# A change to a kernel

A Trainium2 kernel in raw Bass. Each change is traced through the code before it is run; then its result is given, and at the end why.

## The inputs

From the reference program:

~~~python
kernel_name = 'mk_flamingo_gated_d1_seqx_r8_f0e491'
~~~

The reference program's inputs, by name, type and shape:

~~~text
x: float32 [4, 256, 256]
ctx_512: float32 [4, 256, 64]
g_xattn: float32 [1]
g_ffn: float32 [1]
L0_xattn_q_norm_w: float32 [256]
L0_xattn_k_norm_w: float32 [64]
L0_xattn_w_out: float32 [256, 256]
L0_ffn_wq: float32 [256, 2048]
L0_ffn_bq: float32 [2048]
L0_ffn_wk: float32 [256, 2048]
L0_ffn_bk: float32 [2048]
L0_ffn_wv: float32 [256, 2048]
L0_ffn_bv: float32 [2048]
L0_ffn_wo: float32 [2048, 256]
L0_ffn_bo: float32 [256]
L0_ffn_ln1_w: float32 [256]
L0_ffn_ln1_b: float32 [256]
L0_ffn_ln2_w: float32 [256]
L0_ffn_ln2_b: float32 [256]
L0_ffn_w_gate: float32 [256, 4]
L0_ffn_we1: float32 [4, 256, 256]
L0_ffn_be1: float32 [4, 256]
L0_ffn_we2: float32 [4, 256, 256]
L0_ffn_be2: float32 [4, 256]
~~~

## The kernel

This version passes the check below. Parts that the changes do not touch are left out, as marked.

~~~python
from contextlib import ExitStack
import numpy as np
import concourse.bass as bass
from concourse import mybir
F32 = mybir.dt.float32
F32R = mybir.dt.float32r
BF16 = mybir.dt.bfloat16
I32 = mybir.dt.int32
U16 = mybir.dt.uint16
ALU = mybir.AluOpType
ACT = mybir.ActivationFunctionType
AX = mybir.AxisListType
P = 128
B, S, D = 4, 256, 256
NT = B * S // P
KT = D // P
# ... lines 17 to 21 left out
H, HD = 16, 128
NP = H // 2
U = 2 * B
NU = NP * U
LEAD = 6
E, I, IT = 4, 256, 2
NE = E * IT
WE_CUT = (KT * E * I + NE * D) // NP
# ... lines 30 to 32 left out
C_ID, C_MASK, C_XCOS, C_XSIN, C_RCOSQ, C_RSINQ, C_RCOSK, C_RSINK, C_TIE = 0, 128, 384, 416, 448, 704, 960, 1216, 1472
# ... lines 34 to 37 left out
def build_kernel(nc, x, ctx_in, cst, cols, rows, bv, wqkv, wo, w_out_t, w_gate, be2, we, out):
    with ExitStack() as stack:
# ... lines 40 to 45 left out
        x_sb = sb("x_sb", [P, NT, D])
# ... lines 47 to 54 left out
        w_out_sb = sb("w_out_sb", [P, KT, D])
        w_gate_sb = sb("w_gate_sb", [P, KT, 32])
        yacc = sb("yacc", [P, NT, D])
# ... lines 58 to 61 left out
        small = sb("small", [P, 160])
        stg = sb("stg", [P, 3, KT, 256])
        stgo = sb("stgo", [P, 2, D])
# ... lines 65 to 67 left out
        wvH = sb("wvH", [P, KT, 256], F32R)
        wvL = sb("wvL", [P, KT, 256], F32R)
        woH = sb("woH", [P, 2, D], F32R)
        woL = sb("woL", [P, 2, D], F32R)
# ... lines 72 to 89 left out
        oL = o_parts[:, 1, :].rearrange("p (m r n) -> p m r n", m=2, r=2)
        weH = sb("weH", [P, 4096], F32R)
        weL = sb("weL", [P, 4096], F32R)
        stge = sb("stge", [P, WE_CUT])
        we1H = weH[:, 0:2048].rearrange("p (k n) -> p k n", k=KT)
        we1L = weL[:, 0:2048].rearrange("p (k n) -> p k n", k=KT)
        we2H = weH[:, 2048:4096].rearrange("p (e n) -> p e n", e=NE)
        we2L = weL[:, 2048:4096].rearrange("p (e n) -> p e n", e=NE)
        G = sb("G", [P, 2, 512])
# ... lines 99 to 105 stand in the diff
        qpack = q_room[:, :].bitcast(BF16).rearrange("p (x t h s d) -> p x t h s d", x=2, t=2, h=8, s=XS)
        kT = yacc[:, :, :].rearrange("p t n -> p (t n)").bitcast(BF16).rearrange("p (b g n) -> p b g n", b=B, g=XG)
        qT = qk_room[:, :, :].rearrange("p a n -> p (a n)").bitcast(BF16).rearrange("p (x t h n) -> p x t h n", x=2, t=2, h=8)
        v_slots = room[:, 0:NT * XG * VP].rearrange("p (n d) -> p n d", d=VP)
        oT = V[:, 0:2, :]
        WC = sb("WC", [P, 2, 2, P])
        WS = sb("WS", [P, 2, 2, P])
        qf, qf2, qr = G[:, 0, 0:256], G[:, 0, 256:512], G[:, 1, 0:256]
        on = sb("on", [P, 2, D])
# ... lines 115 to 122 left out
        squares = nh[:, 0, 0:64]
        hT = sm[:, :, :].rearrange("p a n -> p (a n)")[:, 0:512].rearrange("p (k n) -> p k n", k=KT)
        bank = [ps(f"bank{n}") for n in range(8)]
        S_B = bank[0:2]
        PT_B = bank[2:4]
        O_B = bank[4:6]
        ident = cst_sb[:, C_ID:C_ID + P]
        ident_bf = bf_sb[:, 0:P]
        mask_bf = bf_sb[:, P:2 * P]
        names = """d_x0 d_x1 d_x2 d_x3 d_ctx d_cst d_ident d_rope d_cols d_rows d_bv d_wout d_small d_wqkv d_wo d_we d_sw0 d_sw1 d_sw2 d_sw3 d_out
        bf_ready dve_seq pool_seq ssk_done k_scale q_table wtab_ready va_ready qn_ready q_parts qpack_ready kpack_ready q_first_pe q_first q0_part q0_late q0_ready k0_part k0_ready
        m6_pe m7_pe m6_free m7_free s_pe s_max st_pe s_exp pv_pe oT_ready o_pe o_done tanh_done
# ... lines 135 to 141 stand in the diff
        x_v = x.rearrange("b (t p) d -> p (b t) d", p=P)
        ctx_v = ctx_in.rearrange("b (t p) d -> p (b t) d", p=P)
        out_v = out.rearrange("b (t p) d -> p (b t) d", p=P)
        def piece(k):
            g, j = divmod(k, 3)
            return (g, 0, [4 * g + n for n in range(4)]) if j == 0 else (g, 1, [4 * g + 2 * (j - 1) + n for n in range(2)])
        def prob_slot(m, z):
            return probs[:, 3 * (m % 2) + z, :]
        M6, M7 = [("Q", 0, 0, 0)], [("K", 0), ("K", 1), ("K", 2)]
# ... lines 151 to 175 left out
        def unrolled_steps(step):
            for T in range(NU + 6):
                step(*divmod(T, U))
        def unit(i, j, lag):
            if not isinstance(i, int):
                return True
            return 0 <= U * i + j - lag < NU
# ... lines 183 to 188 left out
        def value_bank(j):
            return bank[2 + j % 2]
        h2T = qk_room[:, :, :].rearrange("p a n -> p (a n)").rearrange("p (k n) -> p k n", k=KT)
        second_nh = (nh, on)
        def output_bank(m):
            return bank[5 if isinstance(m, int) and m == NU // 2 - 1 else 7]
        def first_bank(n):
            return bank[n]
        def out_bank(m, hf):
            return bank[(6, 2)[m % 2] + hf]
        bank_bf = [bank[n][:, :].bitcast(BF16) for n in (6, 7)]
# ... lines 200 to 202 left out
        def _(sp):
            for b in range(B):
                sp.dma_start(x_sb[:, 2 * b:2 * b + 2, :], x_v[:, 2 * b:2 * b + 2, :]).then_inc(s[f"d_x{b}"], 16)
                if b == 0:
                    sp.dma_start(cst_sb[:, C_MASK + P:C_RCOSQ], cst[:, C_MASK + P:C_RCOSQ]).then_inc(s["d_cst"], 16)
                    sp.dma_start(cst_sb[:, C_ID:C_ID + P], cst[:, C_ID:C_ID + P]).then_inc(s["d_ident"], 16)
                    sp.wait_ge(s["d_x0"], 16)
                    sp.wait_ge(s["d_rows"], 16)
            sp.wait_ge(s["d_ctx"], 32)
            sp.dma_start(cols_sb[:, :], cols).then_inc(s["d_cols"], 16)
            sp.dma_start(cst_sb[:, C_MASK:C_MASK + P], cst[:, C_MASK:C_MASK + P]).then_inc(s["d_rope"], 16)
            sp.dma_start(cst_sb[:, C_RCOSQ:C_END], cst[:, C_RCOSQ:C_END]).then_inc(s["d_rope"], 16)
            sp.dma_start(stg[:, :, :, :], wqkv[0]).then_inc(s["d_wqkv"], 16)
            sp.dma_start(stgo[:, :, :], wo[0]).then_inc(s["d_wo"], 16)
            sp.dma_start(w_out_sb[:, :, :], w_out_t).then_inc(s["d_wout"], 16)
            sp.dma_start(stge[:, :], we[0]).then_inc(s["d_we"], 16)
            sp.wait_ge(s["gate_zero"], 1)
            sp.dma_start(w_gate_sb[:, :, 0:E], w_gate).then_inc(s["d_small"], 16)
            sp.dma_start(bv_cols[:, :], bv.rearrange("o (h d) -> d (o h)", d=HD), allow_slow_non_contiguous=True).then_inc(s["d_bv"], 16)
            sp.wait_ge(s["wv_ready"], 1)
            sp.wait_ge(s["wqk_ready"], 4)
            sp.dma_start(stg[:, :, :, :], wqkv[1]).then_inc(s["d_wqkv"], 16)
            sp.wait_ge(s["wo_ready"], 1)
            sp.dma_start(stgo[:, :, :], wo[1]).then_inc(s["d_wo"], 16)
            def swap(n, q):
                sp.wait_ge(s["chunk_sin"], n + 1)
                sp.dma_start(qk_sw[q][0:64, :], qk_t[q][64:128, :]).then_inc(s[f"d_sw{q}"], 16)
                sp.dma_start(qk_sw[q][64:128, :], qk_t[q][0:64, :]).then_inc(s[f"d_sw{q}"], 16)
            for n in range(LEAD):
                swap(n, n % 4)
            def step(i, j):
                if unit(i, j, -LEAD):
                    swap(U * i + j + LEAD, (j + LEAD) % 4)
                if unit(i, j, 1):
                    sp.wait_ge(s["b_split"], U * i + j)
                    if unit(i, j, 5):
                        sp.wait_ge(s["b_merge"], U * i + j - 4)
                    sp.dma_start_transpose(turned[:, (j - 1) % 4, :, :], halves[:, 1 - j % 2, :, :].rearrange("p h n -> p (h n)")).then_inc(s[f"d_pt{1 - j % 2}"], 16)
# ... lines 241 to 249 stand in the diff
        def _(pool):
            seq = [0]
            def link(ins):
                seq[0] += 1
                ins.then_inc(s["pool_seq"], 1)
                pool.wait_ge(s["pool_seq"], seq[0])
            pool.memset(w_gate_sb[:, :, :], 0.0).then_inc(s["gate_zero"], 1)
            link(pool.memset(room[:, 0:NT * XG * VP], 0.0))
# ... lines 258 to 260 left out
            for t in range(2):
                def table(col, heads):
                    return cst_sb[:, col + t * XD:col + (t + 1) * XD].unsqueeze(1).to_broadcast([P, heads, XD])
# ... lines 264 to 269 left out
            def q_tables(X):
                for t in range(2):
                    c = cst_sb[:, C_XCOS + t * XD:C_XCOS + (t + 1) * XD].unsqueeze(1).to_broadcast([P, 8, XD])
                    sn = cst_sb[:, C_XSIN + t * XD:C_XSIN + (t + 1) * XD].unsqueeze(1).to_broadcast([P, 8, XD])
# ... lines 274 to 279 left out
            def prep(b, X):
# ... lines 281 to 285 left out
                elif b:
# ... lines 287 to 296 left out
                link(pool.tensor_tensor(qf[:, :], qf[:, :], qf2[:, :], ALU.add))
# ... lines 298 to 301 left out
                link(pool.tensor_tensor(r, f, part[:, :, 0, :], ALU.subtract))
                link(pool.tensor_copy(part[:, :, 3, :], r))
                link(pool.tensor_tensor(r, r, part[:, :, 3, :], ALU.subtract))
                pool.tensor_copy(part[:, :, 6, :], r).then_inc(s["q_parts"], 1)
                pool.wait_ge(s["q_parts"], 2 * b + X + 1)
            def keys(b):
# ... lines 308 to 315 left out
                link(pool.tensor_tensor(kf, kf, kf2, ALU.add))
                pool.wait_ge(s["k_scale"], 1 if b == 0 else 2)
                link(pool.tensor_tensor(both(kr), both(kf), small[:, k_scale(b):k_scale(b) + 2].unsqueeze(2).to_broadcast([P, 2, 64]), ALU.mult))
                part = kpack[:, 8 * b:8 * (b + 1), :, :]
                for m in range(3):
# ... lines 321 to 326 left out
                    if m < 2:
                        link(pool.tensor_tensor(heads(kr), heads(kr), part[:, :, m, :], ALU.subtract))
# ... lines 329 to 338 left out
            cut = slice(P, 2 * P)
# ... lines 340 to 345 left out
            link(pool.tensor_tensor(first_qf[:, cut], first_qf[:, cut], first_qf2[:, cut], ALU.add))
            part = qpack[:, 0, 1, :, :, :]
            for m in range(2):
                pool.tensor_copy(part[:, :, 3 * m, :], r if m else f).then_inc(s["q0_late"], 1)
                pool.wait_ge(s["q0_late"], m + 1)
                link(pool.tensor_tensor(r, r if m else f, part[:, :, 3 * m, :], ALU.subtract))
            pool.tensor_copy(part[:, :, 6, :], r).then_inc(s["q_parts"], 1)
            q_tables(1)
            def low_qk(c, p):
# ... lines 355 to 358 left out
                pool.tensor_tensor(wqkL[:, c], stg[:, k, :, r * HD:(r + 1) * HD], wqkH[:, c].bitcast(F32),
                                   ALU.subtract).then_inc(s["wqk_ready"], 1)
            def low_v(p):
                pool.wait_ge(s["wv_half"], p + 1)
                pool.tensor_tensor(wvL[:, :, :], stg[:, W_V, :, :], wvH[:, :, :].bitcast(F32), ALU.subtract).then_inc(s["wv_ready"], 1)
            def low_o(p):
                pool.wait_ge(s["wo_half"], p + 1)
                pool.tensor_tensor(woL[:, :, :], stgo[:, :, :], woH[:, :, :].bitcast(F32), ALU.subtract).then_inc(s["wo_ready"], 1)
# ... lines 367 to 383 left out
            for c in range(4):
                r, k = divmod(c, 2)
                pool.tensor_copy(wqkH[:, c], stg[:, k, :, r * HD:(r + 1) * HD]).then_inc(s["wqk_half"], 1)
                low_qk(c, 0)
            pool.tensor_copy(wvH[:, :, :], stg[:, W_V, :, :]).then_inc(s["wv_half"], 1)
# ... lines 389 to 392 left out
            def hidden_low(b):
# ... lines 394 to 397 left out
                cut = slice(256 * b, 256 * (b + 1))
                parts = slice(0, KT if b < B - 1 else 1)
                pool.tensor_tensor(hL[:, parts, cut], hT[:, parts, :], hH[:, parts, cut].bitcast(F32), ALU.subtract).then_inc(s["h_ready"], 1)
                y = yacc[:, 2 * b:2 * b + 2, :]
                if b < B - 1:
                    pool.wait_ge(s["res_ready"], b + 1)
                else:
                    for t in range(2):
                        n = 2 * b + t
                        pool.tensor_scalar(yacc[:, n, :], x_sb[:, n, :], mv[:, n, 0:1], small[:, 116 + t:117 + t], ALU.subtract, ALU.mult).then_inc(s["res_ready"], 1)
                    pool.wait_ge(s["res_ready"], B + 1)
                pool.tensor_tensor(y, y, rows_sb[:, R_BO:R_BO + D].unsqueeze(1).to_broadcast([P, 2, D]), ALU.add).then_inc(s["yacc_init"], 1)
            def rope_add(n, sw_count, q, c, g):
# ... lines 411 to 413 left out
                pool.tensor_tensor(v, v, qk_sw[q], ALU.subtract).then_inc(s["rope_done"], 1)
# ... lines 415 to 434 left out
            def step(i, j):
# ... lines 436 to 444 left out
                if more and j < 4:
                    if i:
                        low_qk(j, i + 1)
                    elif 1 <= j < 3:
# ... lines 449 to 455 left out
                if j == 7 and not (isinstance(i, int) and i >= NP):
                    pool.wait_ge(s["we_half"], i + 1)
                    cut = bass.ds(WE_CUT * i, WE_CUT)
                    pool.tensor_tensor(weL[:, cut], stge[:, :], weH[:, cut].bitcast(F32), ALU.subtract).then_inc(s["we_ready"], 1)
# ... lines 460 to 465 left out
            def hidden_low2(b):
                pool.wait_ge(s["c_hH"], b + 1)
                cut = slice(256 * b, 256 * (b + 1))
                pool.tensor_tensor(hL[:, :, cut], h2T[:, :, cut], hH[:, :, cut].bitcast(F32), ALU.subtract).then_inc(s["c_h"], 1)
            def middle_low(n):
                pool.wait_ge(s["c_gH"], n + 1)
                pool.tensor_tensor(GL[:, (n // 2) % 2, n % 2, :], G[:, n % 2, :], GH[:, (n // 2) % 2, n % 2, :].bitcast(F32),
                                   ALU.subtract).then_inc(s["c_gL"], 1)
            hidden_low2(0)
            hidden_low2(1)
            for n in range(2 * NE):
# ... lines 477 to 480 left out
        def _(act):
            act.dma_start(rows_sb[:, 0:R_BO], rows[:, 0:R_BO].to_broadcast([P, R_BO])).then_inc(s["d_rows"], 16)
# ... lines 483 to 485 left out
            def square(t):
                if t:
                    act.wait_ge(s["ssk_done"], t)
                act.activation(squares, ctx_sb[:, t, :], ACT.Square, accum_out=small[:, 8 + t:9 + t]).then_inc(s["ssk_done"], 1)
# ... lines 490 to 492 left out
            act.activation(ident_bf, ident, ACT.Copy).then_inc(s["bf_ready"], 1)
            act.wait_ge(s["d_cst"], 16)
            act.activation(mask_bf, cst_sb[:, C_MASK + P:C_MASK + 2 * P], ACT.Copy, scale=-1.0).then_inc(s["bf_ready"], 1)
# ... lines 496 to 499 left out
            act.dma_start(rows_sb[:, R_BO:R_END], rows[:, R_BO:R_END].to_broadcast([P, R_END - R_BO])).then_inc(s["d_rows"], 16)
# ... lines 501 to 506 left out
            def o_evac(b):
                act.wait_ge(s["m6_pe"], m6["OT", b] + 1)
                act.activation(onT[:, :, :, :].rearrange("p k t n -> p (k t n)"), bank[6][:, :], ACT.Copy).then_inc(s["m6_free"], 1)
            def hidden_t(b):
                act.wait_ge(s["m7_pe"], m7["NT", b] + 1)
                act.wait_ge(s["h_ready"], b)
                for k in range(KT):
                    ins = act.activation(hT[:, k, :], bank[7][:, 256 * k:256 * (k + 1)], ACT.Identity, bias=cols_sb[:, B_L1B + k:B_L1B + k + 1],
                                         scale=cols_sb[:, B_L1W + k:B_L1W + k + 1])
                    ins.then_inc(s["hT_done"], 1)
                act.wait_ge(s["hT_done"], KT)
                act.memzero(small[:, 110:111]).then_inc(s["m7_free"], 1)
# ... lines 519 to 522 left out
            def oT_evac(m):
# ... lines 524 to 526 left out
                act.activation(oT[:, m % 2, :], bank[4][:, 0:256], ACT.Copy).then_inc(s["oT_ready"], 1)
            def x_exp(p):
# ... lines 529 to 532 left out
                act.activation(prob_slot(m, z), PT_B[p % 2][:, :], ACT.Exp).then_inc(s["s_exp"], 1)
            def pack(b, X):
                act.wait_ge(s["q_parts"], 2 * b + X + 1)
                v = qpack[:, X, :, :, :, :].rearrange("p t h s d -> p (t h) s d")
                for m, (a, e) in enumerate(((1, 3), (4, 6), (7, 8))):
                    ins = act.activation(v[:, :, a:e, :], v[:, :, 3 * m:3 * m + 1, :].to_broadcast([P, 16, e - a, XD]), ACT.Copy)
                ins.then_inc(s["qpack_ready"], 1)
            def q_slots(X, t):
                t0, t1 = (0, 2) if t is None else (t, t + 1)
                v = qpack[:, X, t0:t1, :, :, :].rearrange("p t h s d -> p (t h) s d")
                for m, (a, e) in enumerate(((1, 3), (4, 6), (7, 8))):
                    if X == 0 and t == 0:
                        act.wait_ge(s["q0_part"], m + 1)
                    elif X == 0:
                        act.wait_ge(s["q0_late" if m < 2 else "q_parts"], (1, 2, 1)[m])
                    ins = act.activation(v[:, :, a:e, :], v[:, :, 3 * m:3 * m + 1, :].to_broadcast([P, 8 * (t1 - t0), e - a, XD]), ACT.Copy)
# ... lines 549 to 563 left out
            act.activation(small[:, 96:98], rows_sb[:, R_GX:R_GX + 2], ACT.Tanh).then_inc(s["tanh_done"], 1)
# ... lines 565 to 589 left out
            def last_h_high():
                cut = slice(256 * (B - 1), 256 * B)
# ... lines 592 to 595 left out
            def v_out(m, b):
                act.wait_ge(s["v_pe"], m + 1)
                act.activation(V[:, 2 * b:2 * b + 2, :].rearrange("p t n -> p (t n)"), bank[6][:, :], ACT.Copy).then_inc(s["v_ready"], 1)
            def high_qk(i, c):
# ... lines 600 to 603 left out
                act.activation(wqkH[:, c], stg[:, k, :, r * HD:(r + 1) * HD], ACT.Copy).then_inc(s["wqk_half"], 1)
            def high_v(i):
                act.wait_ge(s["v_pe"], 4 * i + 4)
                act.activation(wvH[:, :, :], stg[:, W_V, :, :], ACT.Copy).then_inc(s["wv_half"], 1)
# ... lines 608 to 615 left out
            def step(i, j):
# ... lines 617 to 625 left out
                if unit(i, j, 0):
# ... lines 627 to 629 left out
                    for t in range(2):
                        a, e = ((0, P), (P, 3 * P))[t]
                        ins = act.activation(PR[:, q, a:e], sm[:, q, a:e], ACT.Exp, bias=nm[:, q, t:t + 1], scale=-1.0,
# ... lines 633 to 644 left out
                if more and j < 4:
                    if i if isinstance(i, int) else True:
                        high_qk(i, j)
                    elif j < 2:
# ... lines 649 to 664 left out
                if j == 6 and not (isinstance(i, int) and i >= NP - 2):
                    act.wait_ge(s["wqk_ready"], 4 * (i + 2))
                    act.wait_ge(s["wv_ready"], i + 2)
                    act.dma_start(stg[:, :, :, :], wqkv[bass.ds(i + 2, 1)].rearrange("a p w k n -> (a p) w k n")).then_inc(s["d_wqkv"], 16)
            steps(act, step, 2)
            def hidden_high2(b):
                act.wait_ge(s["c_hT"], b + 1)
                act.activation(hH[:, :, 256 * b:256 * (b + 1)], h2T[:, :, 256 * b:256 * (b + 1)], ACT.Copy).then_inc(s["c_hH"], 1)
            hidden_high2(0)
            hidden_high2(1)
            act.wait_ge(s["b_wo"], NU // 2)
            for n in range(2 * NE):
                if n in (2, 4):
                    hidden_high2(1 + n // 2)
# ... lines 679 to 686 stand in the diff
                    act.wait_ge(s["c_gL"], n - 1)
                act.activation(G[:, n % 2, :], bank[n % 2][:, :], ACT.Gelu,
                               bias=cols_sb[:, B_BE1 + m:B_BE1 + m + 1]).then_inc(s["c_gelu"], 1)
                act.wait_ge(s["c_gelu"], n + 1)
                if n >= 4:
                    act.wait_ge(s["c_exp_pe"], 2 * (n // 2 - 1))
                act.activation(GH[:, (n // 2) % 2, n % 2, :], G[:, n % 2, :], ACT.Copy).then_inc(s["c_gH"], 1)
        @block.vector
        def _(dve):
            seq = [0]
            def link(ins):
                seq[0] += 1
                ins.then_inc(s["dve_seq"], 1)
                dve.wait_ge(s["dve_seq"], seq[0])
            def rsqrt_seed(v, y, h):
                dve.tensor_scalar(y.bitcast(I32), v.bitcast(I32), -0.5, RSQRT_SEED, ALU.mult, ALU.add)
                link(dve.tensor_scalar(h, v, -0.5, None, ALU.mult))
            def rsqrt_step(h, y, t, n):
# ... lines 705 to 711 left out
                link(dve.scalar_tensor_tensor(y, t, 1.5, y, ALU.add, ALU.mult))
            SM = lambda a, n: small[:, a:a + n]
            q_scale = lambda n: 32 + n if n < 2 else 52 + n
            def spread(first, last):
                for t in range(first, last):
                    if t % 2 == 0:
                        dve.wait_ge(s[f"d_x{t // 2}"], 16)
                    ins = dve.bn_stats(bnst[:, t, :], x_sb[:, t, :])
# ... lines 720 to 726 left out
            dve.tensor_scalar(SM(16, 2), mv[:, 0:2, 1], 1.0 + EPS, EPS * EPS, ALU.mult, ALU.add)
            dve.wait_ge(s["ssk_done"], 2)
            link(dve.tensor_scalar(SM(18, 2), SM(8, 2), XD / 64, XD * EPS, ALU.mult, ALU.add))
# ... lines 730 to 732 left out
            dve.memset(small[:, 110:111], 0.0).then_inc(s["k_scale"], 1)
            def norm_q(b):
                if b >= 2:
                    dve.wait_ge(s["q_parts"], 2 * (b - 1))
                for t in range(2):
                    n = 2 * b + t
                    ins = dve.tensor_scalar(qn[:, b % 2, t, :], x_sb[:, n, :], mv[:, n, 0:1], small[:, q_scale(n):q_scale(n) + 1], ALU.subtract, ALU.mult)
# ... lines 740 to 746 left out
            cut = slice(0, P)
# ... lines 748 to 753 left out
            link(dve.tensor_tensor(first_qf[:, cut], first_qf[:, cut], first_qf2[:, cut], ALU.add))
            part = qpack[:, 0, 0, :, :, :]
            for m in range(3):
                dve.tensor_copy(part[:, :, 3 * m, :], r if m else f).then_inc(s["q0_part"], 1)
                dve.wait_ge(s["q0_part"], m + 1)
                if m < 2:
                    link(dve.tensor_tensor(r, r if m else f, part[:, :, 3 * m, :], ALU.subtract))
# ... lines 761 to 764 left out
            dve.tensor_scalar(SM(48, 6), SM(10, 6), XD / 64, XD * EPS, ALU.mult, ALU.add)
            link(dve.tensor_scalar(SM(42, 6), mv[:, 2:NT, 1], 1.0 + EPS, EPS * EPS, ALU.mult, ALU.add))
            rsqrt_seed(SM(42, 12), SM(54, 12), SM(70, 12))
            def norm_out(m):
# ... lines 769 to 772 left out
                o = bank[5][:, 0:256].rearrange("p (t h d) -> p t h d", t=2, h=4)
                r = rden[:, m % 2, :, :]
                dve.reciprocal(r.unsqueeze(3), o[:, :, :, XD:XD + 1]).then_inc(s["o_done"], 1)
                dve.wait_ge(s["o_done"], 2 * m + 1)
                ins = dve.tensor_tensor(on[:, :, 64 * g:64 * (g + 1)].rearrange("p t (h d) -> p t h d", d=XD), o[:, :, :, 0:XD],
                                        r.unsqueeze(3).to_broadcast([P, 2, 4, XD]), ALU.mult)
                ins.then_inc(s["o_done"], 1)
            def residual(b, phase):
                v, y, h, w = SM(112, 4), SM(116, 4), SM(120, 4), SM(136, 4)
                xb = x_sb[:, 2 * b:2 * b + 2, :]
                if phase == 0:
                    dve.wait_ge(s["m7_pe"], m7["PJ", b] + 1)
                    dve.wait_ge(s["tanh_done"], 1)
                    ins = dve.scalar_tensor_tensor(xb.rearrange("p t n -> p (t n)"), bank[7][:, :], small[:, 96:97],
                                                   xb.rearrange("p t n -> p (t n)"), ALU.mult, ALU.add)
                    ins.then_inc(s["m7_free"], 1)
                if phase == 1:
                    dve.wait_ge(s["m7_free"], m7["PJ", b] + 1)
                    for t in range(2):
                        ins = dve.bn_stats(bnst[:, t, :], x_sb[:, 2 * b + t, :])
# ... lines 793 to 796 left out
                if phase == 2:
                    dve.tensor_scalar(v[:, 0:2], mv[:, 2 * b:2 * b + 2, 1], EPS, None, ALU.add)
                    link(dve.tensor_scalar(v[:, 2:4], mv[:, 2 * b:2 * b + 2, 1], 1.0 + EPS, EPS * EPS, ALU.mult, ALU.add))
# ... lines 800 to 802 left out
                if phase == 5:
                    if b:
                        dve.wait_ge(s["m7_pe"], m7["NT", b - 1] + 1)
                    for t in range(2):
                        n = 2 * b + t
                        ins = dve.tensor_scalar(nh[:, t, :], x_sb[:, n, :], mv[:, n, 0:1], y[:, 2 + t:3 + t], ALU.subtract, ALU.mult)
                    ins.then_inc(s["nh_ready"], 1)
                    if b < B - 1:
                        for t in range(2):
                            n = 2 * b + t
                            ins = dve.tensor_scalar(yacc[:, n, :], x_sb[:, n, :], mv[:, n, 0:1], y[:, t:t + 1], ALU.subtract, ALU.mult)
                        ins.then_inc(s["res_ready"], 1)
            def affine(b, dst, bank_n, w, bias):
                for k in range(KT):
                    ins = dve.tensor_scalar(dst[:, k, :], bank[bank_n][:, 256 * k:256 * (k + 1)], cols_sb[:, w + k:w + k + 1],
                                            cols_sb[:, bias + k:bias + k + 1], ALU.mult, ALU.add)
                return ins
            def hidden_t(b):
# ... lines 821 to 828 left out
                dve.memset(small[:, 110:111], 0.0).then_inc(s["hT_ready"], 1)
            def x_max(p):
# ... lines 831 to 837 left out
                dve.tensor_reduce(nxm[:, m % 3, a:a + len(heads)], S_B[p % 2][:, :].rearrange("p (h n) -> p h n", h=len(heads)),
                                  AX.X, ALU.max, negate=True).then_inc(s["s_max"], 1)
            for p in range(NPX + VLAG):
# ... lines 841 to 848 left out
                if p == 2:
                    dve.memset(small[:, 110:111], 0.0).then_inc(s["k_scale"], 1)
# ... lines 851 to 862 left out
            def rope_part(out, source, c, col):
                return dve.scalar_tensor_tensor(out.rearrange("p (b t) -> p b t", b=2), source[:, :].rearrange("p (b t) -> p b t", b=2),
                                                qk_bias[:, c:c + 1], cst_sb[:, col:col + 256].unsqueeze(1).to_broadcast([P, 2, 256]),
                                                ALU.add, ALU.mult)
# ... lines 867 to 873 left out
            groups = (slice(0, 512), slice(512, 1024))
# ... lines 875 to 886 left out
            for k in range(KT):
                dve.tensor_scalar(hT[:, k, :], bank[7][:, 256 * k:256 * (k + 1)], cols_sb[:, B_L1W + k:B_L1W + k + 1],
                                  cols_sb[:, B_L1B + k:B_L1B + k + 1], ALU.mult, ALU.add).then_inc(s["hT_half" if k == 0 else "m7_free"], 1)
            dve.wait_ge(s["hH_ready"], B)
            tail = slice(256 * (B - 1), 256 * B)
            dve.tensor_tensor(hL[:, 1, tail], hT[:, 1, :], hH[:, 1, tail].bitcast(F32), ALU.subtract).then_inc(s["hL_half"], 1)
            rope(2)
            rope(3)
            def second_norm(b, phase, batches=1):
                n = 2 * batches
                v, y, h, w = SM(112, n), SM(116, n), SM(120, n), SM(136, n)
                if phase == 0:
                    dve.wait_ge(s["b_yadd"], NU // 2 - B + b + batches)
                    for t in range(n):
                        ins = dve.bn_stats(bnst[:, t, :], yacc[:, 2 * b + t, :])
# ... lines 902 to 905 left out
                if phase == 1:
                    link(dve.tensor_scalar(v, mv[:, 2 * b:2 * b + n, 1], EPS, None, ALU.add))
# ... lines 908 to 910 left out
                if phase == 5:
                    for t in range(n):
                        if b + t // 2 >= 2 and t % 2 == 0:
                            dve.wait_ge(s["c_tr"], b + t // 2 - 1)
                        ins = dve.tensor_scalar(second_nh[(b + t // 2) % 2][:, t % 2, :], yacc[:, 2 * b + t, :], mv[:, 2 * b + t, 0:1],
                                                y[:, t:t + 1], ALU.subtract, ALU.mult)
                        if t % 2:
                            ins.then_inc(s["c_nh"], 1)
            def second_t(b):
                dve.wait_ge(s["c_tr"], b + 1)
                affine(b, h2T[:, :, 256 * b:256 * (b + 1)], 4, B_L2W, B_L2B).then_inc(s["c_hT"], 1)
            def o_low(i, j):
                dve.wait_ge(s["b_oH"], U * i + j - 3)
                h = oH[:, ((j - 4) // 2) % 2, j % 2, :]
                dve.scalar_tensor_tensor(oL[:, ((j - 4) // 2) % 2, j % 2, :], value_bank(j)[:, 0:256], head_bias(j), h.bitcast(F32),
                                         ALU.add, ALU.subtract).then_inc(s["b_oL"], 1)
            def maxima(i, j):
# ... lines 928 to 931 left out
                dve.memset(small[:, 111:112], 0.0)
                dve.tensor_tensor_reduce(sm[:, q, 0:P], S_B[q][:, 0:P], cst_sb[:, C_MASK + P:C_MASK + 256], 1.0, 3e38,
                                         ALU.add, ALU.min, nm[:, q, 0:1])
                dve.tensor_tensor_reduce(sm[:, q, P:3 * P], S_B[q][:, P:3 * P], cst_sb[:, C_MASK:C_MASK + 256], 1.0, 3e38,
                                         ALU.add, ALU.min, nm[:, q, 1:2]).then_inc(s["b_max"], 1)
# ... lines 937 to 945 left out
            def step(i, j):
# ... lines 947 to 962 left out
                if j % 2 == 1 and unit(i, j, 7):
# ... lines 964 to 966 left out
                    y = yacc[:, 2 * b:2 * b + 2, :].rearrange("p t n -> p (t n)")
                    dve.tensor_tensor(y, y, output_bank(B * i + m)[:, :], ALU.add).then_inc(s["b_yadd"], 1)
# ... lines 969 to 971 left out
                if unit(i, j, 0):
                    dve.wait_ge(s["b_exp"], 2 * (T + 1))
                    dve.reciprocal(rs[:, q, :], rs[:, q, :]).then_inc(s["b_recip"], 1)
# ... lines 975 to 978 left out
                    o_low(i, j)
                for b, phase in extra.get(T, []) if isinstance(i, int) and not last else []:
                    second_t(b) if phase < 0 else second_norm(b, phase)
            steps(dve, step)
            for phase in range(6):
                second_norm(2, phase, 2)
            second_t(2)
            second_t(3)
            Gt = lambda a, n: gate[:, a:a + n]
# ... lines 988 to 993 stand in the diff
            link(dve.tensor_reduce(Gt(96, 8), V3(0), AX.X, ALU.max))
            dve.tensor_tensor(V3(32), V3(0), Gt(96, 8).unsqueeze(2).to_broadcast([P, NT, E]), ALU.subtract).then_inc(s["c_gmax"], 1)
            dve.wait_ge(s["c_gexp"], 1)
            link(dve.tensor_reduce(Gt(104, 8), V3(64), AX.X, ALU.add))
            link(dve.reciprocal(Gt(112, 8), Gt(104, 8)))
            link(dve.tensor_tensor(V3(64), V3(64), Gt(112, 8).unsqueeze(2).to_broadcast([P, NT, E]), ALU.mult))
            Q4 = lambda a: gate[:, a:a + 128].rearrange("p (t e f) -> p t e f", e=E, f=E)
            for e in range(E):
                pe_ = V3(64)[:, :, e:e + 1].to_broadcast([P, NT, E])
                dve.tensor_tensor(Q4(120)[:, :, e, :], V3(64), pe_, ALU.is_gt)
                ins = dve.tensor_tensor(Q4(248)[:, :, e, :], V3(64), pe_, ALU.is_equal)
            link(ins)
            tie = cst_sb[:, C_TIE:C_TIE + 16].unsqueeze(1).to_broadcast([P, NT, 16])
            q16 = gate[:, 248:376].rearrange("p (t f) -> p t f", t=NT)
            link(dve.tensor_tensor(q16, q16, tie, ALU.mult))
            link(dve.tensor_tensor(Gt(120, 128), Gt(120, 128), Gt(248, 128), ALU.add))
            rank = gate[:, 408:440]
            link(dve.tensor_reduce(rank, gate[:, 120:248].rearrange("p (n f) -> p n f", f=E), AX.X, ALU.add))
            first, second = gate[:, 120:152], gate[:, 152:184]
            dve.tensor_scalar(first, rank, 0.0, None, ALU.is_equal)
            link(dve.tensor_scalar(second, rank, 1.0, None, ALU.is_equal))
            dve.tensor_tensor(Gt(184, 32), first, Gt(64, 32), ALU.mult)
            link(dve.tensor_tensor(Gt(216, 32), second, Gt(64, 32), ALU.mult))
            dve.tensor_reduce(Gt(376, 8), V3(184), AX.X, ALU.add)
# ... lines 1018 to 1056 stand in the diff
            pe.wait_ge(s["d_ident"], 16)
            def k_turn(b):
                if b == 0:
                    pe.wait_ge(s["k0_ready"], 3)
                else:
                    pe.wait_ge(s["kpack_ready"], b)
                if b:
                    pe.wait_ge(s["m7_free"], m7["K", b])
                for g in range(XG):
# ... lines 1066 to 1082 left out
            def out_turn(b):
# ... lines 1084 to 1086 left out
                for k in range(KT):
                    for t in range(2):
                        ins = pe.transpose(bank[6][:, (2 * k + t) * P:(2 * k + t + 1) * P], on[:, t, k * P:(k + 1) * P], ident)
                ins.then_inc(s["m6_pe"], 1)
            def out_project(b):
# ... lines 1092 to 1096 left out
                for t in range(2):
                    for k in range(KT):
                        ins = pe.matmul(bank[7][:, 256 * t:256 * (t + 1)], onT[:, k, t, :], w_out_sb[:, k, :], start=(k == 0), stop=(k == 1))
                ins.then_inc(s["m7_pe"], 1)
            def norm_turn(b):
# ... lines 1102 to 1104 left out
                for k in range(KT):
                    for t in range(2):
                        ins = pe.transpose(bank[7][:, (2 * k + t) * P:(2 * k + t + 1) * P], nh[:, t, k * P:(k + 1) * P], ident)
# ... lines 1108 to 1123 left out
            def x_turned(p):
# ... lines 1125 to 1130 left out
                if z == 0:
                    by_head = PT_B[p % 2][:, :].rearrange("p (h n) -> p h n", h=4)
                    pe.matmul(by_head, kT[:, b, g, 0:P], qT[:, h // 8, 0, h % 8:h % 8 + 4, :], start=True, stop=False)
                    pe.matmul(by_head, mask_bf, ident_bf.unsqueeze(1).to_broadcast([P, 4, P]), start=False, stop=False)
                    for n in range(4):
                        ins = pe.matmul(by_head[:, n, :], nxm[:, m % 3, n:n + 1].to_broadcast([P, P]), ident_bf, start=False, stop=(n == 3))
                else:
# ... lines 1138 to 1142 left out
                    pe.matmul(by_keys[:, 1, :, :], mask_bf, ident_bf.unsqueeze(1).to_broadcast([P, 2, P]), start=False, stop=False)
                    for n in range(2):
                        ins = pe.matmul(by_keys[:, :, n, :], nxm[:, m % 3, 4 + first + n:5 + first + n].to_broadcast([P, P]),
                                        ident_bf.unsqueeze(1).to_broadcast([P, 2, P]), start=False, stop=(n == 1))
                ins.then_inc(s["st_pe"], 1)
            def x_values(m):
# ... lines 1149 to 1154 left out
                for kt, t in ((0, 0), (0, 1), (1, 1)):
                    for n in range(4):
                        z, c = (0, n) if t == 0 else (1 + n // 2, 2 * kt + n % 2)
                        ins = pe.matmul(bank[4][32 * n:32 * (n + 1), t * P:(t + 1) * P], v_slots[:, XG * (2 * b + kt) + g, :],
                                        prob_slot(m, z)[:, c * P:(c + 1) * P], start=(kt == 0), stop=(kt == t))
                ins.then_inc(s["pv_pe"], 1)
            def o_turn(m):
# ... lines 1162 to 1164 left out
                for t in range(2):
                    ins = pe.transpose(bank[5][:, t * P:(t + 1) * P], oT[:, m % 2, t * P:(t + 1) * P], ident)
# ... lines 1167 to 1213 left out
            def project_qk(n, q, c, g, guard):
                if guard:
                    pe.wait_ge(s["chunk_cos"], n - 1)
                cut = slice(512 * g, 512 * (g + 1))
                three(O_B[q][:, :], [((wqkH[:, c, k, :], wqkL[:, c, k, :]), (hH[:, k, cut], hL[:, k, cut])) for k in range(KT)]).then_inc(s["chunk_pe"], 1)
            def project_v(m, b, guard):
                if guard:
                    pe.wait_ge(s["v_ready"], m)
                for t in range(2):
                    cut = slice((2 * b + t) * P, (2 * b + t + 1) * P)
                    ins = three(bank[6][:, 256 * t:256 * (t + 1)], [((hH[:, k, cut], hL[:, k, cut]), (wvH[:, k, :], wvL[:, k, :])) for k in range(KT)])
                ins.then_inc(s["v_pe"], 1)
            def scores(i, j):
# ... lines 1227 to 1231 left out
                first, second, both = (slice(256 * b + x, 256 * b + y) for x, y in ((0, P), (P, 2 * P), (0, 2 * P)))
# ... lines 1233 to 1258 left out
            def step(i, j):
                T = U * i + j
                q = j % 2
                early = isinstance(i, int) and (T == 0 or T > NU - LEAD)
                if unit(i, j, 0) and not early:
                    scores(i, j)
                if isinstance(i, int) and NU - LEAD <= T < NU - 1:
# ... lines 1266 to 1284 left out
                if j % 2 == 0 and unit(i, j, 6):
# ... lines 1286 to 1288 left out
                    if not (isinstance(i, int) and (i == 0 and mo == 0 or B * i + mo == NU // 2 - 1)):
                        pe.wait_ge(s["b_yadd"], 4 * i + mo)
# ... lines 1291 to 1294 left out
            def second_turn(b):
                pe.wait_ge(s["c_nh"], b + 1)
                if b:
                    pe.wait_ge(s["c_hT"], b)
                for k in range(KT):
                    for t in range(2):
                        ins = pe.transpose(bank[4][:, (2 * k + t) * P:(2 * k + t + 1) * P], second_nh[b % 2][:, t, k * P:(k + 1) * P], ident)
                ins.then_inc(s["c_tr"], 1)
# ... lines 1303 to 1307 left out
            def middle_part(n, first, size):
                c, m = divmod(n, NE)
                cut = slice(512 * c + first, 512 * c + first + size)
                return three(bank[n % 2][:, first:first + size],
                             [((we1H[:, k, m * P:(m + 1) * P], we1L[:, k, m * P:(m + 1) * P]), (hH[:, k, cut], hL[:, k, cut])) for k in range(KT)])
            def middle(n):
                if n >= 2:
                    pe.wait_ge(s["c_gelu"], n - 1)
                if n == NE:
                    pe.wait_ge(s["c_h"], B)
                middle_part(n, 0, 512).then_inc(s["c_mid"], 1)
            def expert_out(m):
                c, e = divmod(m, E)
                pe.wait_ge(s["c_gL"], 2 * m + 2)
                if m < 2:
                    pe.wait_ge(s["b_yadd"], NU // 2)
                for hf in range(2):
                    if m >= 2:
                        pe.wait_ge(s["c_acc"], 2 * (m - 2) + hf + 1)
                    for t in range(2):
                        cut = slice((2 * hf + t) * P, (2 * hf + t + 1) * P)
# ... lines 1329 to 1334 stand in the diff
                for n in range(2):
                    ins = middle_part(n, 256 * b, 256)
                    if b:
                        ins.then_inc(s["c_mid"], 1)
            second_turn(2)
            middle(2)
            second_turn(3)
            middle(3)
            pe.wait_ge(s["c_hT"], B)
            pe.wait_ge(s["d_small"], 16)
            pe.wait_ge(s["b_yadd"], NU // 2)
            for k in range(KT):
                for b in range(B):
                    ins = pe.matmul(bank[5][32 * b:32 * (b + 1), 0:256], w_gate_sb[:, k, :], h2T[:, k, 256 * b:256 * (b + 1)],
                                    start=(k == 0), stop=(k == 1))
            ins.then_inc(s["c_logit"], 1)
            expert_out(0)
            pe.wait_ge(s["c_lgT"], 1)
            for t in range(2):
                ins = pe.transpose(bank[4][:, t * P:(t + 1) * P], nh[:, 0, t * P:(t + 1) * P], ident)
            ins.then_inc(s["c_lg_pe"], 1)
# ... lines 1356 to 1364 stand in the diff
def constants():
    f = np.float32
    c = np.zeros((P, C_END), f)
    c[:, C_ID:C_ID + P] = np.eye(P, dtype=f)
    above = np.triu(np.ones((P, P), f), 1)
    c[:, C_MASK + P:C_MASK + 256] = above * f(BIG)
    def angles(width):
        inv = f(1.0) / f(10000.0) ** (np.arange(0, width, 2, dtype=f) / f(width))
        a = np.arange(S, dtype=f)[:, None] * inv[None, :].astype(f)
# ... lines 1374 to 1379 left out
    scale = f(-1.0 / np.sqrt(HD))
    cos_t, sin_t = np.concatenate([co, co], 1).T, np.concatenate([-si, si], 1).T
    c[:, C_RCOSQ:C_RCOSQ + 256] = cos_t * scale
    c[:, C_RSINQ:C_RSINQ + 256] = sin_t * scale
    c[:, C_RCOSK:C_RCOSK + 256] = cos_t
    c[:, C_RSINK:C_RSINK + 256] = sin_t
    c[:, C_TIE:C_TIE + 16] = np.tril(np.ones((E, E), f), -1).reshape(1, 16)
    return c
def kernel(**inputs):
# ... lines 1389 to 1399 left out
    arrays = {
# ... lines 1401 to 1408 left out
        "wo": w["wo"].reshape(NP, 2, P, D).swapaxes(1, 2),
        "w_out_t": kxn(a["L0_xattn_w_out"].T, KT),
        "w_gate": kxn(w["w_gate"], KT),
        "be2": w["be2"],
        "we": np.concatenate([kxn(w["we1"].transpose(1, 0, 2).reshape(D, E * I), KT).reshape(P, -1),
                              kxn(w["we2"].reshape(E * I, D), NE).reshape(P, -1)], 1).reshape(P, NP, WE_CUT).swapaxes(0, 1),
# ... lines 1415 to 1419 left out
    args.append(nc.dram_tensor("out_y", (B, S, D), F32, kind="ExternalOutput").ap())
# ... lines 1421 to 1423 left out
~~~

## The check

Each version is built for the chip and then run in the instruction-level simulator with its race detector on. The run must end, and the outputs must be finite and agree with the reference within bounds. A version can fail by a data race, a semaphore race, a deadlock, NaN or inf, wrong values, a read of memory that it has not written, or a refusal by the build. The simulator fills memory that was never written with NaN and refuses most reads of bytes that still belong to an earlier tile.

## Change 1, to the kernel above

~~~diff
--- before.py
+++ after.py
@@ -99,7 +99,8 @@
         GH = o_parts[:, :, :].rearrange("p m (k n) -> p m k n", k=IT)
         GL = qk_parts[:, :, :].rearrange("p m (k n) -> p m k n", k=IT)
         gate = sb("gate", [P, 512])
-        be2_rows = stg[:, 0:2, :, :].rearrange("p w k n -> p (w k n)").rearrange("p (e n) -> p e n", e=E)
+        be2_raw, be2_high, be2_low, be2_parts = stg[:, 0, 0, :], stg[:, 0, 1, :], stg[:, 1, 0, :], wvH[:, 0, :]
+        gates_turned = wvL[:, 0, :]
         nh = sb("nh", [P, 2, D])
         qn = sb("qn", [P, 2, 2, D])
         kpack = V[:, :, :].rearrange("p t n -> p (t n)").bitcast(BF16).rearrange("p (n s d) -> p n s d", s=XS, d=XD)
@@ -135,7 +136,7 @@
         nh_ready res_ready hT_half hT_done hH_half hL_half yacc_init hT_ready hH_ready h_ready we_half we_ready
         wqk_ready wqk_half wqk_bias wv_ready wv_half wo_ready wo_half b_recip c_gmax c_gexp c_gdiff chunk_pe chunk_sin chunk_cos rope_done bv_ready
         b_s b_max b_exp b_norm b_split d_pt0 d_pt1 b_merge b_pv b_oH b_oL b_wo b_yadd v_pe v_ready
-        c_nh c_tr c_hT c_hH c_h gate_zero d_be c_logit c_lgT c_lg_pe c_be c_mid c_gelu c_gH c_gL c_exp_pe c_acc c_fin"""
+        c_nh c_tr c_hT c_hH c_h gate_zero d_be c_logit c_lgT c_lg_pe c_half c_pack c_pack_pe c_gT c_be c_badd c_res c_mid c_gelu c_gH c_gL c_exp_pe c_acc"""
         s = {n: sem(n) for n in names.split()}
         def wait(eng, name, value):
             eng.wait_ge(s[name], value)
@@ -241,9 +242,12 @@
             unrolled_steps(step)
             sp.wait_ge(s["wqk_ready"], 4 * NP)
             sp.wait_ge(s["wv_ready"], NP)
-            sp.dma_start(be2_rows, be2.rearrange("(o e) n -> o e n", o=1).to_broadcast([P, E, D])).then_inc(s["d_be"], 16)
+            for q in range(4):
+                for r in range(3):
+                    row = 32 * q + E * r
+                    sp.dma_start(be2_raw[row:row + E, :], be2).then_inc(s["d_be"], 16)
             for b in range(B):
-                sp.wait_ge(s["c_fin"], b + 1)
+                sp.wait_ge(s["c_acc"], 2 * (E * (b // 2) + E - 1) + b % 2 + 1)
                 sp.dma_start(out_v[:, 2 * b:2 * b + 2, :], yacc[:, 2 * b:2 * b + 2, :]).then_inc(s["d_out"], 16)
             sp.wait_ge(s["d_out"], 16 * B)
         @block.gpsimd
@@ -679,8 +683,9 @@
                 if n == 4:
                     act.wait_ge(s["c_gmax"], 1)
                     act.activation(gate[:, 64:96], gate[:, 32:64], ACT.Exp).then_inc(s["c_gexp"], 1)
+                if n == 5:
                     act.wait_ge(s["c_gdiff"], 1)
-                    act.activation(gate[:, 400:408], gate[:, 392:400], ACT.Exp).then_inc(s["c_gexp"], 1)
+                    act.activation(gate[:, 400:408], gate[:, 392:400], ACT.Tanh, scale=-0.5).then_inc(s["c_gexp"], 1)
                 c, m = divmod(n, NE)
                 act.wait_ge(s["c_mid"], n + 1)
                 if n >= 2:
@@ -988,6 +993,25 @@
             V3 = lambda a: gate[:, a:a + 32].rearrange("p (t e) -> p t e", e=E)
             dve.wait_ge(s["c_logit"], 1)
             dve.tensor_copy(nh[:, 0, :], bank[5][:, 0:256]).then_inc(s["c_lgT"], 1)
+            dve.wait_ge(s["d_be"], 16 * 12)
+            is_low, is_high = small[:, 142:143], small[:, 143:144]
+            by_quad = ident.rearrange("p (q w) -> p q w", q=4)
+            half_g, minus_half_g = small[:, 140:141], small[:, 141:142]
+            dve.tensor_scalar(half_g, small[:, 97:98], 0.5, None, ALU.mult)
+            dve.tensor_scalar(minus_half_g, small[:, 97:98], -0.5, None, ALU.mult)
+            dve.tensor_reduce(is_high, by_quad[:, :, 0:2 * E], AX.XY, ALU.add)
+            dve.tensor_reduce(is_low, by_quad[:, :, 2 * E:3 * E], AX.XY, ALU.add)
+            link(dve.tensor_copy(be2_high.bitcast(F32R), be2_raw))
+            link(dve.tensor_tensor(be2_low, be2_raw, be2_high, ALU.subtract))
+            link(dve.tensor_scalar(be2_low, be2_low, is_low, None, ALU.mult))
+            dve.scalar_tensor_tensor(be2_parts, be2_high, is_high, be2_low, ALU.mult, ALU.add).then_inc(s["c_half"], 1)
+            def residual_form(b):
+                y = yacc[:, 2 * b:2 * b + 2, :].rearrange("p t n -> p (t n)")
+                xb = x_sb[:, 2 * b:2 * b + 2, :].rearrange("p t n -> p (t n)")
+                dve.scalar_tensor_tensor(y, y, small[:, 97:98], xb, ALU.mult, ALU.add).then_inc(s["c_res"], 1)
+            dve.wait_ge(s["b_yadd"], NU // 2)
+            residual_form(0)
+            residual_form(1)
             dve.wait_ge(s["c_lg_pe"], 1)
             link(dve.tensor_copy(Gt(0, 32).rearrange("p (b t e) -> p t b e", t=2, e=E),
                                  bank[4][:, 0:256].rearrange("p (t b w) -> p t b w", t=2, b=B)[:, :, :, 0:E]))
@@ -1018,39 +1042,51 @@
             link(dve.tensor_reduce(Gt(384, 8), V3(216), AX.X, ALU.add))
             dve.tensor_tensor(Gt(392, 8), Gt(384, 8), Gt(376, 8), ALU.subtract).then_inc(s["c_gdiff"], 1)
             dve.wait_ge(s["c_gexp"], 2)
-            link(dve.tensor_scalar(Gt(248, 8), Gt(400, 8), 1.0, None, ALU.add))
-            link(dve.reciprocal(Gt(256, 8), Gt(248, 8)))
-            link(dve.tensor_tensor(Gt(264, 8), Gt(256, 8), Gt(400, 8), ALU.mult))
+            dve.tensor_scalar(Gt(256, 8), Gt(400, 8), half_g, half_g, ALU.mult, ALU.add)
+            link(dve.tensor_scalar(Gt(264, 8), Gt(400, 8), minus_half_g, half_g, ALU.mult, ALU.add))
             dve.tensor_tensor(V3(120), V3(120), Gt(256, 8).unsqueeze(2).to_broadcast([P, NT, E]), ALU.mult)
             link(dve.tensor_tensor(V3(152), V3(152), Gt(264, 8).unsqueeze(2).to_broadcast([P, NT, E]), ALU.mult))
             link(dve.tensor_tensor(Gt(0, 32), Gt(120, 32), Gt(152, 32), ALU.add))
-            dve.wait_ge(s["d_be"], 16)
-            dve.wait_ge(s["b_yadd"], NU // 2)
-            for m in range(2 * E):
+            packed = nh[:, 1, :].rearrange("p (n w) -> p n w", w=32)
+            link(dve.tensor_copy(packed[:, :, 0:E].bitcast(F32R), V3(0)))
+            dve.tensor_copy(packed[:, :, 2 * E:3 * E], packed[:, :, 0:E])
+            dve.tensor_tensor(packed[:, :, E:2 * E].bitcast(F32R), V3(0), packed[:, :, 0:E], ALU.subtract).then_inc(s["c_pack"], 1)
+            def accumulate(m):
                 c, e = divmod(m, E)
                 for hf in range(2):
                     b = 2 * c + hf
-                    if m:
+                    dve.wait_ge(s["c_exp_pe"], 2 * m + hf + 1)
+                    if e == 0:
+                        dve.wait_ge(s["c_res"], b + 1)
+                    elif e == 1:
+                        dve.wait_ge(s["c_badd"], b + 1)
+                    else:
                         dve.wait_ge(s["c_acc"], 2 * (m - 1) + hf + 1)
-                    for t in range(2):
-                        n = 2 * b + t
-                        ins = dve.scalar_tensor_tensor(yacc[:, n, :], be2_rows[:, e, :], gate[:, 4 * n + e:4 * n + e + 1], yacc[:, n, :],
-                                                       ALU.mult, ALU.add)
-                    ins.then_inc(s["c_be"], 1)
-                for hf in range(2):
-                    b = 2 * c + hf
-                    dve.wait_ge(s["c_exp_pe"], 2 * m + hf + 1)
-                    dve.wait_ge(s["c_be"], 2 * m + hf + 1)
                     for t in range(2):
                         n = 2 * b + t
                         ins = dve.scalar_tensor_tensor(yacc[:, n, :], out_bank(m, hf)[:, 256 * t:256 * (t + 1)],
                                                        gate[:, 4 * n + e:4 * n + e + 1], yacc[:, n, :], ALU.mult, ALU.add)
                     ins.then_inc(s["c_acc"], 1)
-                    if e == E - 1:
-                        dve.wait_ge(s["c_acc"], 2 * m + hf + 1)
-                        y = yacc[:, 2 * b:2 * b + 2, :].rearrange("p t n -> p (t n)")
-                        xb = x_sb[:, 2 * b:2 * b + 2, :].rearrange("p t n -> p (t n)")
-                        dve.scalar_tensor_tensor(y, y, small[:, 97:98], xb, ALU.mult, ALU.add).then_inc(s["c_fin"], 1)
+            def add_biases(c):
+                dve.wait_ge(s["c_be"], c + 1)
+                for hf in range(2):
+                    b = 2 * c + hf
+                    dve.wait_ge(s["c_acc"], 2 * E * c + hf + 1)
+                    y = yacc[:, 2 * b:2 * b + 2, :].rearrange("p t n -> p (t n)")
+                    dve.tensor_tensor(y, y, bank[4 + hf][:, :], ALU.add).then_inc(s["c_badd"], 1)
+            accumulate(0)
+            dve.wait_ge(s["c_pack_pe"], 1)
+            dve.tensor_copy(gates_turned, bank[4][:, 0:256]).then_inc(s["c_gT"], 1)
+            add_biases(0)
+            accumulate(1)
+            residual_form(2)
+            residual_form(3)
+            accumulate(2)
+            accumulate(3)
+            accumulate(4)
+            add_biases(1)
+            for m in range(5, 2 * E):
+                accumulate(m)
         @block.tensor
         def _(pe):
             pe.wait_ge(s["bf_ready"], 2)
@@ -1329,6 +1365,22 @@
                         ins = three(out_bank(m, hf)[:, 256 * t:256 * (t + 1)],
                                     [((GH[:, m % 2, k, cut], GL[:, m % 2, k, cut]), (we2H[:, 2 * e + k, :], we2L[:, 2 * e + k, :])) for k in range(IT)])
                     ins.then_inc(s["c_exp_pe"], 1)
+            def pack_turn():
+                pe.wait_ge(s["c_pack"], 1)
+                for t in range(2):
+                    ins = pe.transpose(bank[4][:, t * P:(t + 1) * P], nh[:, 1, t * P:(t + 1) * P], ident)
+                ins.then_inc(s["c_pack_pe"], 1)
+            def second_bias(c):
+                if c == 0:
+                    pe.wait_ge(s["c_gT"], 1)
+                    pe.wait_ge(s["c_half"], 1)
+                else:
+                    pe.wait_ge(s["c_badd"], 2)
+                for n in range(4):
+                    rows_ = slice(32 * n, 32 * n + 3 * E)
+                    ins = pe.matmul(bank[4 + n // 2][:, 256 * (n % 2):256 * (n % 2 + 1)], gates_turned[rows_, c * P:(c + 1) * P], be2_parts[rows_, :],
+                                    start=True, stop=True)
+                ins.then_inc(s["c_be"], 1)
             pe.wait_ge(s["we_ready"], NP)
             for b in range(2):
                 pe.wait_ge(s["c_h"], b + 1)
@@ -1356,9 +1408,15 @@
             expert_out(1)
             middle(4)
             middle(5)
+            pack_turn()
             middle(6)
-            for n in range(7, 2 * NE):
+            middle(7)
+            second_bias(0)
+            expert_out(2)
+            for n in range(8, 2 * NE):
                 middle(n)
+                if n == 11:
+                    second_bias(1)
                 if n % 2:
                     expert_out((n - 3) // 2)
             expert_out(2 * E - 1)
~~~

### Trace

1. Hunks in order.
 - Aliases: `be2_raw` = stg[:,0,0], `be2_high` = stg[:,0,1], `be2_low` = stg[:,1,0], `be2_parts` = wvH[:,0], `gates_turned` = wvL[:,0], each [128,256].
 - Names: `c_fin` goes; `c_half c_pack c_pack_pe c_gT c_badd c_res` come.
 - SP: twelve loads of `be2` into stg; output waits move to `c_acc`.
 - ACT: the second gate activation moves to n == 5 and becomes Tanh with scale -0.5.
 - DVE: split of be2, `residual_form`, new gate weights, packing in nh[:,1], new `accumulate` and `add_biases`.
 - PE: `pack_turn` on bank 4, `second_bias` on banks 4 and 5, new call order.

2. The be2 loads. `row = 32 * q + E * r` gives 0,4,8, 32,36,40, up to 96,100,104; each load moves [4,256]. They are disjoint, and add 12*16 = 192 to `d_be`. DVE waits for 192, the full count, so no partial sum is trusted. SP issues them after `wqk_ready` 32 and `wv_ready` 8. Those come from Pool's low halves, which wait for the high copies, so every stg reader is finished. Rows 12 to 31 of each quadrant keep the last wqkv layer, which is written and finite.

3. Does DVE's write of wvH or wvL meet a reader? Pool's last `low_v` is covered by `wv_ready` 8 through `d_be`. PE's last `project_v` precedes the gate matmuls, and DVE has waited for `c_logit`. The Trainium skill's tensor engine page says matmuls complete in program order, so `c_logit` covers them.

4. Masks. `by_quad` is ident as [128,4,32]. Row p has its one at w = p%32. `is_high` is 1 for w 0..7 and `is_low` for w 8..11. `be2_parts` is therefore bH, bH, bL, and 0 elsewhere. `is_low` is read two links later, `is_high` three. Columns 140 to 143 of small lie above SM(136,4) and below 160; no printed line uses them, but the left-out lines cannot be checked. small[:,97] was covered by `tanh_done` in `residual`.

5. Rounding. `be2_high.bitcast(F32R)` is written, then read as F32 after a link; the difference goes to `be2_low`, linked, masked, linked. The final op writes the F32R tensor wvH. Operands are SBUF, all on the same partitions. These are legal forms for DVE.

6. Gate weights. The old first weight is 1/(1+exp(d)) with d = second - first. With t = tanh(-d/2) this is 0.5 + 0.5t. New: Gt(256) = g/2*t + g/2, Gt(264) = -g/2*t + g/2. Both carry the factor g. The first op is not linked but the second is, and the existing pairs have the same dependency shape: in-order engine, wait on the later one. `residual_form` makes y = y*g + x, so later sums with g-scaled gates give x + g*(y + experts + biases), the old result.

7. Packing. V3(0) is [128,8,4]; `packed` is [128,8,32]. Slots are gH, gL, gH. Against bH, bH, bL this gives gH*bH + gL*bH + gH*bL. Columns 12 to 31 of each group hold old normalised hidden values, finite. Was nh[:,1] free? Its last PE reader is `second_turn(2)`, covered by `c_tr`. `c_pack` sits on the last of three ops; the copy before it is earlier on the same in-order engine.

8. `pack_turn`: block t holds tiles 4t..4t+3, so row 32*(n%4)+w, column 128t+token. Bank 4's earlier reader, the copy to Gt(0,32), is linked before `c_pack`. DVE copies bank 4 to `gates_turned` after `c_pack_pe`, and `second_bias(0)` waits for `c_gT` and `c_half`. Tile 4c+n goes to bank 4+n//2, half n%2, which is batch 2c+n//2, t = n%2. `add_biases` reads bank 4+hf for b = 2c+hf. Indices agree. Bank 5's logits were read before `c_lgT`.

9. Is `second_bias` legal? K = 12, start partitions 0, 32, 64, 96, M = 128, N = 256, one bank each, all start=True. Start positions are allowed. However n = 0 and n = 1 are different row tiles writing the same bank 4 on all four quadrants, with nothing but queue order between them; likewise n = 2 and 3 in bank 5. The skill's PSUM page says different row tiles must not write one bank at once, and that the chip reports a collision. On hardware this is a real hazard. Whether the simulator's detector looks inside one engine's in-order queue for it is not settled by the printed lines. The second start clears bits only, and neither group accumulates, so values survive in the simulator if it treats PE in order.

10. Accumulate counts. m = 0: waits `c_exp_pe` 1, 2 and `c_res` 1, 2; sets `c_acc` 1, 2. `add_biases(0)`: `c_be` 1, `c_acc` 1, 2; `c_badd` 1, 2. m = 1: `c_badd` 1, 2. m = 2: `c_acc` 3, 4. m = 4: `c_res` 3, 4. `add_biases(1)`: `c_be` 2, `c_acc` 9, 10. m = 5: `c_badd` 3, 4. m = 7: `c_acc` 13, 14. Every read-after-write on yacc has a wait. SP waits for 7, 8, 15, 16, and m = 3 and 7 give exactly those; the bias is before them in the chain.

11. Could the new order stall? PE: `expert_out(0)`, logits turned, `expert_out(1)`, `middle(4)`, `middle(5)`, `pack_turn`. `c_pack` needs `c_gexp` 2. ACT at n = 4 needs `c_gmax`, then `c_mid` 5, which PE has issued. At n = 5 it needs `c_gdiff`, which DVE reaches after `c_gexp` 1. No dependence on `pack_turn`. Next `middle(6)` and `middle(7)` need `c_gelu` 5 and 6; gelu of n = 5 needs `c_mid` 6, present.

12. `second_bias(0)` needs `c_gT`; DVE before it does `accumulate(0)`, needing `c_exp_pe` 2 and DVE's own `c_res` 2. `expert_out(2)` needs `c_acc` 1, 2, set already. At n = 9, `expert_out(3)` needs `accumulate(1)`, whose experts are done. At n = 11, `second_bias(1)` needs `c_badd` 2, present; `expert_out(4)` needs `c_acc` 5, 6, set by `accumulate(2)`. DVE's `accumulate(4)` then runs, and `add_biases(1)` finds `c_be` 2. The tail `expert_out(7)` needs `c_acc` 11, 12. No cycle. ACT's n = 8 needs `c_exp_pe` 6, from `expert_out(2)` ahead of `middle(8)`.

13. Is yacc touched early by `residual_form(0)`? It waits for `b_yadd` 32, and `second_norm` is earlier on DVE. x_sb is only read.

14. Weighing. Values, counts, waits and aliases close. The riskiest access is the pair of row-tiled writes to bank 4 in `second_bias`; only PE queue order closes it, and the printed lines do not settle whether the detector accepts that. The riskiest alias, wvH, closes with `dve.wait_ge(s["c_logit"], 1)`. The forecast leans to a pass, with a bank conflict as the chief alternative.

Verdict before the run: it passes the check (chance of passing: 62 in 100).

### Result

The version failed with a data race.

~~~text
PsumBankConflict: PSUM bank conflict (core 0): PE WRITE(bank4) and the earlier PE WRITE(bank4) both use PSUM bank 4, partitions 0-31, and nothing orders them: the earlier instruction is PE instruction #2489 and engine PE is only synchronized with PE instructions through #2476. PSUM collision: two Tensor Engine matmuls from different row tiles (stationary operands at SBUF partitions 0 and 32, tiling mode 32x128) write the same PSUM bank quadrant (partitions 0-127 and 0-127) without ordering. The PE array runs different row tiles of one tiling mode concurrently; on trn2 this is NRT error 1004 (PSUM_COLLISION) at 4 or more fp32 columns per matmul and silently wrong sums at 1-2 columns.
Prior Instruction I-5775 :  PE Matmult wait:S[c_half]>=1 out=[dt.float32@bank4_set:[[512, 128], [1, 256]]] in=[dt.float32r@wvH_set:[[512, 12], [1, 256]], dt.float32r@wvL_set:[[512, 12], [1, 128]]] start_tensor_calc=True stop_tensor_calc=True tile_size=(32, 128) tile_position=(0, 0) 
Current Instruction I-5776 :  PE Matmult out=[dt.float32@bank4_set+256:[[512, 128], [1, 256]]] in=[dt.float32r@wvH_set+16384:[[512, 12], [1, 256]], dt.float32r@wvL_set+16384:[[512, 12], [1, 128]]] start_tensor_calc=True stop_tensor_calc=True tile_size=(32, 128) tile_position=(32, 0) 
~~~

## Trying a fix

Step 9 found it: `second_bias` I-5775 and I-5776 are n = 0 and n = 1, stationary partitions 0 and 32, both in bank 4; n = 2, 3 repeat it in bank 5. Each second write needs a completion wait: banks 0 to 3, 6 and 7 serve `middle_part` and `out_bank`.

~~~diff
--- before.py
+++ after.py
@@ -1069,5 +1069,5 @@
                     ins.then_inc(s["c_acc"], 1)
             def add_biases(c):
-                dve.wait_ge(s["c_be"], c + 1)
+                dve.wait_ge(s["c_be"], 4 * (c + 1))
                 for hf in range(2):
                     b = 2 * c + hf
@@ -1379,7 +1379,9 @@
                 for n in range(4):
                     rows_ = slice(32 * n, 32 * n + 3 * E)
+                    if n % 2:
+                        pe.wait_ge(s["c_be"], 4 * c + n)
                     ins = pe.matmul(bank[4 + n // 2][:, 256 * (n % 2):256 * (n % 2 + 1)], gates_turned[rows_, c * P:(c + 1) * P], be2_parts[rows_, :],
                                     start=True, stop=True)
-                ins.then_inc(s["c_be"], 1)
+                    ins.then_inc(s["c_be"], 1)
             pe.wait_ge(s["we_ready"], NP)
             for b in range(2):
~~~

Each matmul now raises `c_be`, and n = 1 and n = 3 wait for 4c + 1 and 4c + 3, so the earlier write to their bank has completed. Those counts come from matmuls already issued, so PE cannot stall. `add_biases` needs 4 and 8; the second call's increments follow `c_badd` 2, after DVE's first wait. The remaining risk is a later fault in `accumulate` or the output path that this stop hid, but their counts close. Chance of passing: 86 in 100.

The patched version passed the check.

The run confirms that the waits on `c_be` before n = 1 and n = 3 satisfy the detector and that outputs and counts agree; the patched version was not run on a chip. The patch cures the fault, in banks 4 and 5 and for both values of c. Of the four matmuls of one call only n = 1 and n = 2 can still overlap; `second_bias` keeps its place in the call order. No other printed place shows the slip.

## Why change 1 failed

The deciding rule is the one on the Trainium skill's PSUM page: different row tiles may not access one bank at the same time, and software must order them. Queue order is not enough, since the array runs different row tiles concurrently. The page reports error 1004 at 4 or more columns, so a chip is harmed too. Before the change no matmul added be2: DVE did, from `be2_rows`.

The trace in hindsight. Step 9 found the pair, the bank and the rule, and called it "a real hazard". It then left open whether the detector "looks inside one engine's in-order queue", and step 14 said "only PE queue order closes it". Queue order does not close it, so this should have been ranked a certain fault: `second_bias` issues each pair back to back in every schedule. The remark that values survive the second start answers a different question, because the collision does not depend on accumulation.

The closest older code, the gate matmuls into `bank[5][32 * b:32 * (b + 1), 0:256]`, contracts all 128 partitions and varies only the column tile, so it gave no cover. Among the other recounts that decide the case, step 2 (192 for `d_be`) and step 10 (7, 8, 15 and 16 for the output waits, 9 and 10 for `add_biases(1)`) hold, and the patched version leaves them as they were. Step 6 leaned partly on existing pairs of the same shape; the linked op between write and read is what protects `Gt(256, 8)`.

To carry over. When a change slices matmul operands at partitions 32n with a small contraction, list row tile and output bank for each matmul; two writes from different row tiles of one tiling mode to one bank and quadrant need a wait or an explicit drain between them, whether or not the two are adjacent in the queue, and PE queue order does not count.
